# Loading of the two expert bias tables between the routing phase and the expert phase: separate semaphores, an earlier first load, and later waits on the Vector engine

A Trainium2 kernel in raw Bass, reviewed for correctness before it was run.

## The reference

~~~python
import numpy as np
import jax
import jax.numpy as jnp
def _softmax(x, axis=-1):
    return jax.nn.softmax(x, axis=axis)
def _gelu(x):
    return jax.nn.gelu(x, approximate=True)
def _silu(x):
    return jax.nn.silu(x)
def _sigmoid(x):
    return jax.nn.sigmoid(x)
def _layernorm(x, axis=-1, eps=1e-05):
    m = jnp.mean(x, axis=axis, keepdims=True)
    v = jnp.var(x, axis=axis, keepdims=True)
    return (x - m) / jnp.sqrt(v + eps)
def _scatter_add(tgt, idx, src, axis=0):
    return tgt.at[idx].add(src)
def _segment_sum(src, seg, n):
    return jax.ops.segment_sum(src, seg, n)
kernel_name = 'mk_gnn_ffn_d1_gnn_r8_df852d'
def setup_inputs(seed: int=0):
    np.random.seed(seed)
    _w = jnp.asarray
    def _rec_inputs():
        import jax
        import jax.numpy as jnp
        _gk = jax.random.key(seed)
        x = -0.0001884 + 1 * jax.random.normal(jax.random.fold_in(_gk, 1), (12500, 256), jnp.float32)
        _s = jax.random.randint(jax.random.fold_in(_gk, 2), (100000,), 0, 12500, jnp.int32)
        _d = jax.random.randint(jax.random.fold_in(_gk, 3), (100000,), 0, 12500, jnp.int32)
        _loop = jnp.arange(12500, dtype=jnp.int32)
        src = jnp.concatenate([_s, _d, _loop])
        dst = jnp.concatenate([_d, _s, _loop])
        _o = jnp.argsort(dst, stable=True)
        src = src[_o]
        dst = dst[_o]
        edge_weight = -0.000423496 + 0.100023 * jax.random.normal(jax.random.fold_in(_gk, 12), (212500,), jnp.float32)
        return (x, src, dst, edge_weight)
    x, src, dst, edge_weight = _rec_inputs()
    def _L0_gnn_setup():
        import jax, jax.numpy as jnp
        import numpy as np
        BLOCK_DIMS = [8] * 32
        def _mask_indices():
            d = sum(BLOCK_DIMS)
            mask = np.ones((d, d), dtype=np.int8)
            off = 0
            for b in BLOCK_DIMS:
                mask[off:off + b, off:off + b] = 0
                off += b
            rows, cols = np.nonzero(mask)
            return (d, rows.astype(np.int32), cols.astype(np.int32))
        key = jax.random.key(seed)
        k1, k2 = jax.random.split(key)
        d, rows, cols = _mask_indices()
        N = 62500
        X = jax.random.normal(k1, (N, d), dtype=jnp.float32)
        w_est = 0.1 * jax.random.normal(k2, (rows.shape[0],), dtype=jnp.float32)
        return {'X': X, 'w_est': w_est, 'rows': jnp.asarray(rows), 'cols': jnp.asarray(cols)}
    _L0_gnn_all = _L0_gnn_setup()
    _L0_gnn_in = {k: v for k, v in _L0_gnn_all.items() if k in ()}
    del _L0_gnn_all
    def _L0_ffn_setup():
        import jax, jax.numpy as jnp
        import numpy as np
        E = 8
        K = 2
        D = 256
        H = 512
        DOUT = 256
        EPS = 1e-05
        key = jax.random.key(seed)
        ks = jax.random.split(key, 9)
        s = 0.02
        return {'x': jax.random.normal(ks[0], (4, 1024, D), jnp.float32), 'gamma': 1.0 + 0.05 * jax.random.normal(ks[1], (D,), jnp.float32), 'beta': 0.05 * jax.random.normal(ks[2], (D,), jnp.float32), 'Wr': 0.01 * jax.random.normal(ks[3], (D, E), jnp.float32), 'br': jnp.zeros((E,), jnp.float32), 'W1': s * jax.random.normal(ks[4], (E, D, H), jnp.float32), 'b1': s * jax.random.normal(ks[5], (E, H), jnp.float32), 'W2': s * jax.random.normal(ks[6], (E, H, DOUT), jnp.float32), 'b2': s * jax.random.normal(ks[7], (E, DOUT), jnp.float32)}
    _L0_ffn_all = _L0_ffn_setup()
    _L0_ffn_in = {k: v for k, v in _L0_ffn_all.items() if k in ('gamma', 'beta', 'Wr', 'br', 'W1', 'b1', 'W2', 'b2')}
    del _L0_ffn_all
    return {'x': x, 'src': src, 'dst': dst, 'edge_weight': edge_weight, 'L0_ffn_gamma': _L0_ffn_in['gamma'], 'L0_ffn_beta': _L0_ffn_in['beta'], 'L0_ffn_Wr': _L0_ffn_in['Wr'], 'L0_ffn_br': _L0_ffn_in['br'], 'L0_ffn_W1': _L0_ffn_in['W1'], 'L0_ffn_b1': _L0_ffn_in['b1'], 'L0_ffn_W2': _L0_ffn_in['W2'], 'L0_ffn_b2': _L0_ffn_in['b2']}
def reference(x, src, dst, edge_weight, L0_ffn_gamma, L0_ffn_beta, L0_ffn_Wr, L0_ffn_br, L0_ffn_W1, L0_ffn_b1, L0_ffn_W2, L0_ffn_b2):
    import jax
    import jax.numpy as jnp
    def _L0_gnn_ref(X, w_est, rows, cols):
        import jax, jax.numpy as jnp
        import numpy as np
        BLOCK_DIMS = [8] * 32
        def _mask_indices():
            d = sum(BLOCK_DIMS)
            mask = np.ones((d, d), dtype=np.int8)
            off = 0
            for b in BLOCK_DIMS:
                mask[off:off + b, off:off + b] = 0
                off += b
            rows, cols = np.nonzero(mask)
            return (d, rows.astype(np.int32), cols.astype(np.int32))
        d = X.shape[1]
        W = jnp.zeros((d, d), dtype=X.dtype).at[rows, cols].set(w_est)
        return X @ W
    def _L0_ffn_ref(x, gamma, beta, Wr, br, W1, b1, W2, b2):
        import jax, jax.numpy as jnp
        import numpy as np
        E = 8
        K = 2
        D = 256
        H = 512
        DOUT = 256
        EPS = 1e-05
        mu = jnp.mean(x, axis=-1, keepdims=True)
        var = jnp.mean(jnp.square(x - mu), axis=-1, keepdims=True)
        xn = (x - mu) * jax.lax.rsqrt(var + EPS) * gamma + beta
        logits = jnp.einsum('bsd,de->bse', xn, Wr) + br
        top_vals, top_idx = jax.lax.top_k(logits, K)
        w = jax.nn.softmax(top_vals, axis=-1)
        w_full = jnp.einsum('bsk,bske->bse', w, jax.nn.one_hot(top_idx, E, dtype=w.dtype))
        y = jnp.zeros(x.shape[:-1] + (DOUT,), x.dtype)
        for e in range(E):
            h = jax.nn.gelu(jnp.einsum('bsd,dh->bsh', xn, W1[e]) + b1[e], approximate=False)
            y_e = jnp.einsum('bsh,hd->bsd', h, W2[e]) + b2[e]
            y = y + y_e * w_full[..., e, None]
        return y
    x = x + _L0_gnn_ref(_layernorm(x, axis=-1), edge_weight, src, dst)
    x = x + _L0_ffn_ref(_layernorm(x, axis=-1)[None], L0_ffn_gamma, L0_ffn_beta, L0_ffn_Wr, L0_ffn_br, L0_ffn_W1, L0_ffn_b1, L0_ffn_W2, L0_ffn_b2)[0]
    return x
_drawn_inputs = setup_inputs
def setup_inputs(seed=0):
    import zlib
    import numpy as np
    out = dict(_drawn_inputs(seed))
    spreads = {'L0_ffn_br': (0.0, 0.1)}
    factors = {'L0_ffn_gamma': 5.996, 'L0_ffn_beta': 5.055, 'L0_ffn_b1': 8.0, 'L0_ffn_b2': 4.26}
    for name, (base, spread) in spreads.items():
        noise = np.random.default_rng([zlib.crc32(name.encode()), seed]).standard_normal(out[name].shape)
        drawn = base * np.exp(spread * noise) if base else spread * noise
        out[name] = jnp.asarray(drawn.astype(out[name].dtype))
    for name, factor in factors.items():
        out[name] = (out[name] * factor).astype(out[name].dtype)
    return out
~~~

## The kernel before

This version passed the check below.

Parts that the change does not touch are left out, as marked.

~~~python
import numpy as np
import concourse.bass as bass
from concourse import mybir
from contextlib import ExitStack
F32 = mybir.dt.float32
F32R = mybir.dt.float32r
BF16 = mybir.dt.bfloat16
I32 = mybir.dt.int32
U32 = mybir.dt.uint32
ALU = mybir.AluOpType
ACT = mybir.ActivationFunctionType
AX = mybir.AxisListType
P = 128
N, D = 12500, 256
NEDGE = 212500
E, H = 8, 512
EPS = 1e-5
KD, KH = D // P, H // P
EROWS, ECOLS = 125, NEDGE // 125
EBLK = -(-ECOLS // P)
ELAST = ECOLS - (EBLK - 1) * P
HALF = 2
EARLY = 1
ROW0 = 9
PICK = 8
ROUNDS = -(-EBLK * EROWS // PICK)
G = 7
TILES = -(-N // P)
GROUPS = TILES // G
PARTS = ((0, 4), (4, G))
PAIRS = [(s, min(s + 2, G)) for s in range(0, G, 2)]
NP = len(PAIRS)
LAST = N - (TILES - 1) * P
CAP = (TILES + 1) * P
NT = 204
SPARE = NT - 2 * N // P
TABLE = NT + 4
SLOTS = E * CAP + SPARE * P
META = 4
ROW = D + META
OUT_ROWS = N + P
SB = 4
PIECES = E * KD
ZB = 4
# ... lines 45 to 52 left out
X_STEPS = 26
STATS_STEPS = 26
ROUTE_STEPS = 16
PLACE_STEPS = 10
# ... lines 57 to 74 left out
def build(nc, x, src, dst, edge_weight, gamma, beta, Wr, br, W1, b1, W2, b2, out):
    ctx = ExitStack()
    with ctx:
        def sb(name, shape, dt):
            return ctx.enter_context(nc.sbuf_tensor(name, shape, dt))
        def sem(name):
            return ctx.enter_context(nc.semaphore(name))
        slots = nc.dram_tensor("slots", [SLOTS, ROW], F32, kind="Internal").ap()
        b1_dram = nc.dram_tensor("b1_dram", [E, H], F32, kind="Internal").ap()
# ... lines 84 to 87 left out
        XG = G * D
# ... lines 89 to 101 left out
        ECT = EBLK * EROWS
# ... lines 103 to 117 left out
        EO = 4 * D + ZB * ROW
        ysb = [arena_s[:, EO + i * D:EO + (i + 1) * D] for i in range(2)]
        b1all = arena_x[:, 0:E * H].rearrange("p (e h) -> p e h", e=E)
        b2all = arena_z[:, 0:E * D].rearrange("p (e d) -> p e d", e=E)
        hact = [arena_z[:, E * D + i * H:E * D + (i + 1) * H] for i in range(2)]
        ysum = [arena_z[:, E * D + 2 * H + i * D:E * D + 2 * H + (i + 1) * D] for i in range(2)]
# ... lines 124 to 156 left out
        beaten = sb("beaten", [P, PICK], F32)
        alive = sb("alive", [P, PICK], F32)
        n_edge = sb("n_edge", [P, 1], F32)
        n_maxf = sb("n_maxf", [1, 1], F32)
        n_max = sb("n_max", [1, 1], I32)
        bn6 = sb("bn6", [P, 2, G, 6], F32)
        mv = sb("mv", [P, 2, G, 2], F32)
        var_u = sb("var_u", [P, 2, G], F32)
        rs_a = sb("rs_a", [P, 2, G], F32)
        rs = sb("rs", [P, 2, G], F32)
        shift = sb("shift", [P, 2, G], F32)
        lg = sb("lg", [P, G, E], F32)
        lg2 = sb("lg2", [P, G, E], F32)
        tmp8 = sb("tmp8", [P, G, E], F32)
        tmp8b = sb("tmp8b", [P, G, E], F32)
        oh = sb("oh", [P, 2, G, E], F32)
        best = sb("best", [P, 2, G], F32)
        which = sb("which", [P, 2, G], F32)
        chosen = sb("chosen", [P, E, G + 1], BF16)
        earlier = sb("earlier", [P, E, G + 1], BF16)
        running = sb("running", [P, E, G + 1], BF16)
        rowok = sb("rowok", [P, 1], F32)
        rank = sb("rank", [P, G, E], F32)
        gap = sb("gap", [P, G], F32)
        egap = sb("egap", [P, G], F32)
        esum = sb("esum", [P, G], F32)
        wtop = sb("wtop", [P, G], F32)
        wsec = sb("wsec", [P, G], F32)
        pos = [sb(f"pos{i}", [P, 2, G], U32) for i in range(2)]
        cnt = sb("cnt", [P, E], F32)
        cnt_i = sb("cnt_i", [P, E], I32)
        tiles_i = sb("tiles_i", [P, E], I32)
        tiles_f = sb("tiles_f", [P, E], F32)
        ends = sb("ends", [P, E], F32)
        jump = sb("jump", [P, E], F32)
        tile_e = sb("tile_e", [P, TABLE], F32)
        tile_i = sb("tile_i", [1, 2, TABLE], I32)
        tail_i = sb("tail_i", [1, E], I32)
        filler = sb("filler", [P, ROW], F32)
        xh = [sb(f"xh{i}", [P, D], F32R) for i in range(2)]
        xl = [sb(f"xl{i}", [P, D], F32R) for i in range(2)]
        hh = [sb(f"hh{i}", [P, H], F32R) for i in range(2)]
        hl = sb("hl", [P, H], F32R)
        second = [sb(f"second{i}", [P, 1], F32) for i in range(ZB)]
        ywt = [sb(f"ywt{i}", [P, 1], F32) for i in range(ZB)]
        yid = [sb(f"yid{i}", [P, 1], U32) for i in range(ZB)]
        psum = ctx.enter_context(nc.psum_tensor("psum", [P, 8, 512], F32))
        bank = [psum[:, i, :] for i in range(8)]
        s_const = sem("s_const")
        dve_passed = sem("dve_passed")
        pool_passed = sem("pool_passed")
        raw_in = sem("raw_in")
        small_in = sem("small_in")
        keys_ready = sem("keys_ready")
        score_zeroed = sem("score_zeroed")
        block_turned = sem("block_turned")
        block_out = sem("block_out")
        edge_step = sem("edge_step")
        n_edge_ready = sem("n_edge_ready")
        n_edge_turned = sem("n_edge_turned")
        n_max_ready = sem("n_max_ready")
        wanted_ready = sem("wanted_ready")
        weights_in = sem("weights_in")
        diag_ready = sem("diag_ready")
        rows_ready = sem("rows_ready")
        hot_ready = sem("hot_ready")
        new_ready = sem("new_ready")
        merged = sem("merged")
        table_ready = sem("table_ready")
        stage_in = [sem(f"stage_in{i}") for i in range(SB)]
        w_high = sem("w_high")
        w_product = sem("w_product")
        w_scaled = sem("w_scaled")
        w_low = sem("w_low")
        w_read = sem("w_read")
        bias_added = sem("bias_added")
        bias_out = sem("bias_out")
        bias_in = sem("bias_in")
        lbias_mm = sem("lbias_mm")
        lbias_ready = sem("lbias_ready")
        wrg_ready = sem("wrg_ready")
        scratch_ready = sem("scratch_ready")
        x_in = [[sem(f"x_in{i}_{h}") for h in range(2)] for i in range(2)]
        x1_out = [sem(f"x1_out{h}") for h in range(2)]
        stats_step = sem("stats_step")
        x_step = sem("x_step")
        x_scale_ready = sem("x_scale_ready")
        z_scale_ready = sem("z_scale_ready")
        xn_ready = sem("xn_ready")
        xT_mm = sem("xT_mm")
        xT_ready = sem("xT_ready")
        g_ready = sem("g_ready")
        g_added = sem("g_added")
        z_ready = sem("z_ready")
        zT_mm = sem("zT_mm")
        zT_ready = sem("zT_ready")
        logits_ready = sem("logits_ready")
        route_step = sem("route_step")
        place_step = sem("place_step")
        gap_ready = sem("gap_ready")
        egap_ready = sem("egap_ready")
        chosen_ready = sem("chosen_ready")
        rank_ready = sem("rank_ready")
        routed = sem("routed")
        sent = [sem(f"sent{i}") for i in range(2)]
        count_mm = sem("count_mm")
        count_step = sem("count_step")
        tables_ready = sem("tables_ready")
        filled = sem("filled")
        z_in = [sem(f"z_in{i}") for i in range(ZB)]
        zx_mm = sem("zx_mm")
        xh_ready = sem("xh_ready")
        xl_ready = sem("xl_ready")
        meta_step = sem("meta_step")
        meta_ready = sem("meta_ready")
        h_mm = sem("h_mm")
        h_added = sem("h_added")
        h_ready = sem("h_ready")
        hT_mm = sem("hT_mm")
        hh_ready = sem("hh_ready")
        hl_ready = sem("hl_ready")
        y_mm = sem("y_mm")
        y_added = sem("y_added")
        y_ready = [sem(f"y_ready{i}") for i in range(2)]
        y_out = [sem(f"y_out{i}") for i in range(2)]
        x_tiled = x[0:(TILES - 1) * P, :].rearrange("(n p) d -> p n d", p=P)
        out_tiled = out[0:(TILES - 1) * P, :].rearrange("(n p) d -> p n d", p=P)
        block = ctx.enter_context(nc.Block())
        @block.sync
        def _(sp):
            for i, a in enumerate((src, dst)):
                sp.dma_start(raw[i].bitcast(a.dtype), a.rearrange("(p c) -> p c", p=EROWS)).then_inc(raw_in, 16)
            sp.dma_start(wr[:, :, :], Wr.rearrange("(k p) e -> p k e", p=P)).then_inc(small_in, 16)
            with nc.allow_non_contiguous_dma(reason="two values a partition"):
                sp.dma_start(gam[:, :], gamma.rearrange("(k p) -> p k", p=P)).then_inc(small_in, 16)
                sp.dma_start(bet[:, :], beta.rearrange("(k p) -> p k", p=P)).then_inc(small_in, 16)
            sp.dma_start(brb[:, :], br.rearrange("(a e) -> a e", a=1).to_broadcast([P, E])).then_inc(small_in, 16)
            sp.dma_start(b1row[:, :], b1).then_inc(small_in, 16)
            sp.wait_ge(block_turned, EBLK)
            def load_x(g, b, h, full=True):
                lo, hi = PARTS[h]
                if full or h == 0:
                    sp.dma_start(xg[b][:, lo:hi, :], x_tiled[:, bass.ds(g * G + lo, hi - lo), :]).then_inc(x_in[b][h], 16)
                else:
                    sp.dma_start(xg[b][:, lo:hi - 1, :], x_tiled[:, g * G + lo:g * G + hi - 1, :]).then_inc(x_in[b][h], 16)
                    sp.dma_start(xg[b][0:LAST, G - 1, :], x[(TILES - 1) * P:N, :]).then_inc(x_in[b][h], 16)
            def turn_over(g, b, load=True, full=True):
                for h, (lo, hi) in enumerate(PARTS):
                    sp.wait_ge(g_added, NP * g + (hi + 1) // 2)
                    sp.dma_start(out_tiled[:, bass.ds(g * G + lo, hi - lo), :], x1g[:, lo:hi, :]).then_inc(x1_out[h], 16)
                    if load:
                        load_x(g + 2, b, h, full)
            w1_pieces = W1.rearrange("(i u) (k p) h -> i u k p h", u=2, p=P)
            w2_pieces = W2.rearrange("(i u) (k p) d -> i u k p d", u=2, p=P)
            def load_w1(i, b):
                before = SB * i + b + 1 - SB
                wait_from(sp, w_read, before)
                wait_from(sp, w_product, before)
                sp.dma_start(stage[b], w1_pieces[bass.ds(i, 1), b // 2, b % 2, :, :].rearrange("a p h -> p (a h)")).then_inc(stage_in[b], 16)
            for b in range(SB):
                load_w1(0, b)
            for h in range(2):
                load_x(0, 0, h)
            with sp.Fori(1, E // 2) as i:
                for b in range(SB):
                    load_w1(i, b)
            def load_w2(i, b):
                sp.dma_start(stage[b].rearrange("p (k d) -> p k d", k=2),
                             w2_pieces[bass.ds(i, 1), b // 2, 2 * (b % 2):2 * (b % 2) + 2, :, :].rearrange("a k p d -> p (a k) d")).then_inc(stage_in[b], 16)
            for b in range(SB):
                sp.wait_ge(w_read, PIECES - SB + b + 1)
                sp.wait_ge(w_product, PIECES - SB + b + 1)
                load_w2(0, b)
            def more_w2(lo, hi):
                with sp.Fori(lo, hi) as i:
                    for b in range(SB):
                        sp.wait_ge(w_low, PIECES + SB * (i - 1) + b + 1)
                        load_w2(i, b)
            more_w2(1, HALF)
            sp.wait_ge(table_ready, 1)
            for h in range(2):
                load_x(1, 1, h)
            more_w2(HALF, E // 2)
            sp.wait_ge(bias_added, 1)
            sp.dma_start(b1_dram, b1row[:, :]).then_inc(bias_out, 16)
            with sp.Fori(0, GROUPS // 2 - 2) as i:
                for u in range(2):
                    turn_over(2 * i + u, u)
            turn_over(GROUPS - 4, 0)
            turn_over(GROUPS - 3, 1, full=False)
            turn_over(GROUPS - 2, 0, load=False)
            lo, hi = PARTS[1]
            sp.wait_ge(g_added, NP * GROUPS)
            sp.dma_start(out_tiled[:, (GROUPS - 1) * G:(GROUPS - 1) * G + lo, :], x1g[:, 0:lo, :]).then_inc(x1_out[0], 16)
            sp.dma_start(out_tiled[:, (GROUPS - 1) * G + lo:TILES - 1, :], x1g[:, lo:G - 1, :]).then_inc(x1_out[1], 16)
            sp.dma_start(out[(TILES - 1) * P:N, :], x1g[0:LAST, G - 1, :]).then_inc(x1_out[1], 16)
            sp.wait_ge(s_const, 4)
            sp.dma_start(out[N:OUT_ROWS, :], filler[:, 0:D]).then_inc(filled, 16)
            sp.dma_start(slots[E * CAP:SLOTS, :].rearrange("(n p) d -> p n d", p=P),
                         filler[:, :].unsqueeze(1).to_broadcast([P, SPARE, ROW])).then_inc(filled, 16)
            sp.wait_ge(tables_ready, 1)
            for e in range(E):
                r = sp.value_load(tail_i[0:1, e:e + 1], min_val=0, max_val=E * CAP)
                sp.dma_start(slots[bass.ds(r, P), :], filler[:, :]).then_inc(filled, 16)
            sp.wait_ge(filled, 16 * (E + 2))
            for b in range(2):
                sp.wait_ge(sent[b], 16 * 2 * G * GROUPS // 2)
            for b in range(2):
                for h in range(2):
                    sp.wait_ge(x_in[b][h], 16 * GROUPS // 2 + 16 * (b + h == 2))
            sp.wait_ge(bias_out, 16)
            def load_z(i, u):
                r = sp.value_load(tile_i[0:1, 1, bass.ds(4 * i + u, 1)], min_val=0, max_val=SLOTS - P)
                sp.dma_start(zin[u % ZB][:, :], slots[bass.ds(r, P), :]).then_inc(z_in[u % ZB], 16)
            for h in range(2):
                sp.wait_ge(x1_out[h], 16 * (GROUPS + h))
            for u in range(ZB):
                load_z(0, u)
            sp.dma_start(b1all, b1_dram.rearrange("(a e) h -> a e h", a=1).to_broadcast([P, E, H])).then_inc(bias_in, 16)
            sp.dma_start(b2all, b2.rearrange("(a e) d -> a e d", a=1).to_broadcast([P, E, D])).then_inc(bias_in, 16)
            with sp.Fori(1, NT // ZB) as i:
                for u in range(ZB):
                    sp.wait_ge(zx_mm, ZB * i + u - 3)
                    sp.wait_ge(meta_ready, ZB * i + u - 3)
                    load_z(i, u)
        @block.gpsimd
        def _(pool):
            for i in range(EBLK):
                lo, hi = i * P, min((i + 1) * P, ECOLS)
                pool.iota(place_raw[:, lo:hi], pattern=[[0, hi - lo]], base=(ROW0 << 20) + (i << 16), channel_multiplier=1 << 20)
            pool.memset(filler[:, 0:D], 0.0)
            pool.memset(filler[:, D + 1:ROW], 0.0).then_inc(s_const, 1)
            pool.iota(filler[:, D:D + 1], pattern=[[0, 1]], base=N, channel_multiplier=1, allow_small_or_imprecise_dtypes=True)
            pool.memset(ident[:, :], 0.0).then_inc(s_const, 1)
            pool.memset(onesb[:, :], 1.0)
            pool.memset(before[:, :], 1.0).then_inc(s_const, 1)
            pool.wait_ge(s_const, 3)
            pool.affine_select(out=ident[:, :], in_=ident[:, :], compare_op=ALU.not_equal, fill=1.0,
                               base=0, pattern=[[-1, P]], channel_multiplier=1)
            pool.affine_select(out=before[:, :], in_=before[:, :], compare_op=ALU.is_gt, fill=0.0,
                               base=0, pattern=[[1, P]], channel_multiplier=-1)
            pool.memset(ones[:, :], 1.0)
            pool.memset(table[:, :, :], 0.0)
            pool.memset(bet_e[:, :, :, :], 0.0)
            pool.iota(first_no[:, :], pattern=[[0, 1]], base=1 - ROW0 * ECOLS, channel_multiplier=1, allow_small_or_imprecise_dtypes=True)
            pool.memset(score, 0.0).then_inc(score_zeroed, 1)
            pool.memset(running[:, :, 1:G + 1], 1.0)
            pool.memset(running[:, :, 0:1], 0.0)
            pool.memset(chosen[:, :, 0:1], 0.0)
            pool.memset(tile_e[:, :], 0.0)
            pool.iota(iota_d[:, :], pattern=[[1, D]], base=0, channel_multiplier=0, allow_small_or_imprecise_dtypes=True)
            pool.iota(iota_e[:, :], pattern=[[1, E]], base=0, channel_multiplier=0, allow_small_or_imprecise_dtypes=True)
            pool.iota(first_e[:, :], pattern=[[-1, E]], base=E, channel_multiplier=0, allow_small_or_imprecise_dtypes=True)
            pool.iota(base_e[:, :], pattern=[[CAP, E]], base=0, channel_multiplier=0, allow_small_or_imprecise_dtypes=True)
            pool.iota(rowok[:, :], pattern=[[0, 1]], base=0, channel_multiplier=1, allow_small_or_imprecise_dtypes=True)
            pool.iota(tok[:, :], pattern=[[P, G]], base=0, channel_multiplier=1, allow_small_or_imprecise_dtypes=True).then_inc(s_const, 1)
            def low(ready, c, target, full, high):
                wait_apart(pool, ready, c, pool_passed)
                pool.tensor_tensor(target, full, high, ALU.subtract).then_inc(w_low, 1)
            pool.wait_ge(block_turned, EBLK)
            pool.memset(table_id[:, :, :], 0.0).then_inc(scratch_ready, 1)
            def fetch(r):
                wait_apart(pool, wanted_ready, r + 1, pool_passed)
                for j in range(PICK):
                    pool.indirect_dma_start(pw[:, j:j + 1], None, edge_weight.rearrange("(n a) -> n a", a=1),
                                            bass.IndirectOffsetOnAxis(ap=wanted[:, j:j + 1], axis=0)).then_inc(weights_in, 16)
            fetch(0)
            with pool.Fori(0, E) as e:
                for k in range(KD):
                    wait_apart(pool, w_high, 2 * e + k + 1, pool_passed)
                    low(w_product, 2 * e + k + 1, w1l[:, bass.ds(e, 1), k, :].rearrange("p a h -> p (a h)"), scaled[k],
                        w1h[:, bass.ds(e, 1), k, :].rearrange("p a h -> p (a h)").bitcast(F32))
            with pool.Fori(0, E // 2) as i:
                for b in range(SB):
                    e, k = 2 * i + b // 2, b % 2
                    low(w_high, PIECES + SB * i + b + 1, w2l[:, bass.ds(e, 1), 2 * k:2 * k + 2, :].rearrange("p a k d -> p (a k d)"), stage[b],
                        w2h[:, bass.ds(e, 1), 2 * k:2 * k + 2, :].rearrange("p a k d -> p (a k d)").bitcast(F32))
            pool.wait_ge(n_max_ready, 1)
            most = pool.value_load(n_max[0:1, 0:1], min_val=0, max_val=ECT)
            with pool.If(most > PICK):
                with pool.Fori(1, ROUNDS) as r:
                    with pool.If(most > PICK * r):
                        fetch(r)
            def send(g, b, full=True):
                wait_apart(pool, routed, g + 1, pool_passed)
                for s in range(G):
                    n = P if full or s < G - 1 else LAST
                    for k in range(2):
                        pool.indirect_dma_start(slots[:, :], bass.IndirectOffsetOnAxis(ap=pos[b][0:n, k, s:s + 1], axis=0),
                                                zg[b][0:n, s, :], None).then_inc(sent[b], 16)
            with pool.Fori(0, GROUPS // 2 - 1) as i:
                for u in range(2):
                    send(2 * i + u, u)
            send(GROUPS - 2, 0)
            send(GROUPS - 1, 1, full=False)
            def scatter_add(i, u):
                b = u % 2
# ... lines 454 to 461 left out
            for h in range(2):
                pool.wait_ge(x1_out[h], 16 * (GROUPS + h))
            pool.wait_ge(filled, 16 * (E + 2))
            for u in range(ZB):
# ... lines 466 to 472 left out
        def _(pe):
# ... lines 474 to 572 left out
            group(1, 1, older=False)
            with pe.Fori(1, GROUPS // 2) as i:
                for u in range(2):
                    group(2 * i + u, u)
            group(GROUPS, 0, x_side=False)
            ranks(GROUPS - 1)
            pe.wait_ge(routed, GROUPS)
            nc.tensor.matmul(bank[6][:, 0:E], onesb[:, :], earlier[:, :, G], start=True, stop=True).then_inc(count_mm, 1)
            pe.wait_ge(tables_ready, 1)
# ... lines 582 to 637 left out
        def _(dve):
# ... lines 639 to 652 left out
            for k in range(KD):
                v.tensor_scalar(wrg[:, k, :], wr[:, k, :], gam[:, k:k + 1], None, ALU.mult)
                v.tensor_copy(bet_e[:, k, :, :].rearrange("p a b -> p (a b)")[:, 0:E * E:E + 1], bet[:, k:k + 1].to_broadcast([P, E]))
                last = v.tensor_scalar(betb[:, k, :], ones[:, :], bet[:, k:k + 1], None, ALU.mult)
            last.then_inc(wrg_ready, 1)
# ... lines 658 to 664 left out
            def over_tiles(a):
                return a.unsqueeze(1).to_broadcast([P, G, E])
            def over_experts(a):
                return a.unsqueeze(2).to_broadcast([P, G, E])
            def rsqrt(t, a):
                u, w, r = var_u[:, a, :], rs_a[:, a, :], rs[:, a, :]
# ... lines 671 to 688 left out
            def x_scales(g, b, loads=1, first=False):
                t = Steps(dve, x_step, X_STEPS * g)
                for s in range(G):
                    for h, (lo, hi) in enumerate(PARTS):
                        if s == lo:
                            dve.wait_ge(x_in[b][h], 8 * (g - b) + 16 * (loads if h == 1 else 1))
                    t.did(v.bn_stats(bn6[:, 1, s, :], xg[b][:, s, :]))
                    yield
# ... lines 697 to 710 left out
            def over_columns(a):
                return a.unsqueeze(2).to_broadcast([P, PICK, P])
            def pick_round(r, start, spare=iter(())):
                t = Steps(dve, edge_step, start)
# ... lines 715 to 725 left out
                t.wait(apart=dve_passed)
                t.did(v.tensor_tensor(diag_key, ident[:, :].unsqueeze(1).to_broadcast([P, PICK, P]), over_columns(pkey[:, :]), ALU.mult))
                v.tensor_tensor(diag_no, ident[:, :].unsqueeze(1).to_broadcast([P, PICK, P]), over_columns(number[:, :]), ALU.mult).then_inc(diag_ready, 1)
                t.did(v.match_replace(out=score, in_to_replace=top[:, :], in_values=score, imm_value=0.0))
                t.did(v.tensor_scalar(pki[:, :], pkey[:, :], 1.0, None, ALU.subtract))
# ... lines 731 to 896 left out
                for _ in rsqrt(t, 0):
                    fill(scales)
                    fill(router)
                t.wait()
                shifts(0, z_scale_ready)
                for _ in scales:
                    pass
                for _ in router:
                    pass
                assert t.n == STATS_STEPS, t.n
            group(0, 0, first=True)
            group(1, 1)
            with dve.Fori(1, GROUPS // 2 - 1) as i:
                for u in range(2):
                    group(2 * i + u, u)
            group(GROUPS - 2, 0, loads=2)
            group(GROUPS - 1, 1, last=True)
            for _ in place(GROUPS - 2, 0):
                pass
            for _ in route(GROUPS - 1, 1, full=False):
                pass
            for _ in place(GROUPS - 1, 1):
                pass
            t = Steps(dve, count_step, 0)
            dve.wait_ge(count_mm, 1)
            t.then(v.tensor_copy(cnt[:, :], bank[6][:, 0:E]))
            t.did(v.tensor_tensor(tail_i[:, :], cnt[0:1, :], base_e[0:1, :], ALU.add))
            t.then(v.tensor_scalar(cnt_i[:, :], cnt[:, :], float(P - 1), None, ALU.add))
            t.then(v.tensor_scalar(tiles_i[:, :], cnt_i[:, :], 7, None, ALU.arith_shift_right))
            t.then(v.tensor_copy(tiles_f[:, :], tiles_i[:, :]))
            t.did(v.tensor_tensor_scan(out=ends[:, :], data0=ones[:, 0:E], data1=tiles_f[:, :], initial=0.0, op0=ALU.mult, op1=ALU.add))
            t.did(v.tensor_scalar(jump[:, :], tiles_f[:, :], float(-P), float(CAP), ALU.mult, ALU.add))
            t.then(v.tensor_scalar(tile_row[:, :], iota_d[:, 0:TABLE], float(P), None, ALU.mult))
            for e in range(E):
                t.did(v.scalar_tensor_tensor(out=tile_e[:, :], in0=iota_d[:, 0:TABLE], scalar=ends[:, e:e + 1], in1=tile_e[:, :], op0=ALU.is_ge, op1=ALU.add))
                t.then(v.tensor_scalar(tmp_t[:, :], iota_d[:, 0:TABLE], ends[:, e:e + 1], jump[:, e:e + 1], ALU.is_ge, ALU.mult))
                t.then(v.tensor_tensor(tile_row[:, :], tile_row[:, :], tmp_t[:, :], ALU.add))
            v.tensor_scalar(tile_i[:, 0, :], tile_e[0:1, :], float(E - 1), None, ALU.min)
            v.tensor_copy(tile_i[:, 1, :], tile_row[0:1, :]).then_inc(tables_ready, 1)
            def meta(i, u):
                j, b = 4 * i + u, u % ZB
                z = zin[b]
                dve.wait_ge(z_in[b], 16 * (i + u // ZB) + 16)
                wait_from(dve, y_out[u % 2], 32 * i + 16 * (u // 2) - 16)
                v.tensor_scalar(second[b][:, :], z[:, D + 1:D + 2], tile_e[:, bass.ds(j, 1)], None, ALU.not_equal).then_inc(meta_step, 1)
                dve.wait_ge(meta_step, j + 1)
                v.tensor_copy(yid[b][:, :], z[:, D:D + 1])
                v.scalar_tensor_tensor(out=ywt[b][:, :], in0=second[b][:, :], scalar=z[:, D + 3:D + 4], in1=z[:, D + 2:D + 3],
                                       op0=ALU.mult, op1=ALU.add).then_inc(meta_ready, 1)
            def x_low(i, u):
                b = u % 2
                dve.wait_ge(xh_ready, 4 * i + u + 1)
                v.tensor_tensor(xl[b][:, :], bank[b][:, 0:D], xh[b][:, :].bitcast(F32), ALU.subtract).then_inc(xl_ready, 1)
            def h_low(i, u):
                j, b = 4 * i + u, u % 2
                dve.wait_ge(hh_ready, j + 1)
                wait_from(dve, y_mm, j)
                v.tensor_tensor(hl[:, :], bank[4 + b][:, :], hh[b][:, :].bitcast(F32), ALU.subtract).then_inc(hl_ready, 1)
            def h_bias(i, u, e):
                j, b = 4 * i + u, u % 2
                wait_from(dve, hT_mm, j - 1)
                dve.wait_ge(h_mm, j + 1)
                v.tensor_tensor(hact[b], bank[2 + b], b1all[:, bass.ds(e, 1), :].rearrange("p a h -> p (a h)"), ALU.add).then_inc(h_added, 1)
            def y_bias(i, u, e):
                j, b = 4 * i + u, u % 2
                wait_from(dve, y_ready[b], 2 * i + u // 2)
                dve.wait_ge(y_mm, j + 1)
                v.tensor_tensor(ysum[b], bank[6 + b][:, 0:D], b2all[:, bass.ds(e, 1), :].rearrange("p a d -> p (a d)"), ALU.add).then_inc(y_added, 1)
            def tile_step(i, u, es, left=4):
                if left > 3:
                    x_low(i, u + 3)
                if left > 2:
                    h_bias(i, u + 2, es[u + 2])
                if left > 1:
                    meta(i, u + 1)
                    h_low(i, u + 1)
                y_bias(i, u, es[u])
            dve.wait_ge(bias_in, 2 * 16)
            es = experts(nc, dve, tile_i[:, 0, :], 0)
            x_low(0, 0)
            x_low(0, 1)
            h_bias(0, 0, es[0])
            x_low(0, 2)
            h_bias(0, 1, es[1])
            meta(0, 0)
            h_low(0, 0)
            for u in range(4):
                tile_step(0, u, es)
            with dve.Fori(1, NT // 4 - 1) as i:
                es = experts(nc, dve, tile_i[:, 0, :], i)
                for u in range(4):
                    tile_step(i, u, es)
            es = experts(nc, dve, tile_i[:, 0, :], NT // 4 - 1)
            for u in range(4):
                tile_step(NT // 4 - 1, u, es, 4 - u)
        @block.scalar
        def _(act):
            def copy(out_, in_):
                return nc.scalar.activation(out_, in_, ACT.Copy)
            act.wait_ge(s_const, 4)
            act.wait_ge(score_zeroed, 1)
            tv = score.rearrange("p (b r) -> p b r", b=EBLK)
            for q in range(4):
                hi = min(4 * q + 4, EBLK)
                act.wait_ge(block_turned, hi)
                full = hi - 4 * q - (1 if q == 3 else 0)
                bv = bank[q].rearrange("p (b r) -> p b r", b=4)
                ins = copy(tv[:, 4 * q:4 * q + full, :], bv[:, 0:full, 0:EROWS])
                if q == 3:
                    ins = copy(tv[0:ELAST, EBLK - 1, :], bv[0:ELAST, full, 0:EROWS])
                ins.then_inc(block_out, 1)
            act.wait_ge(small_in, 80)
            def high1(i, b):
                e, k = 2 * i + b // 2, b % 2
                act.wait_ge(stage_in[b], 16 * i + 16)
                nc.scalar.activation(w1h[:, bass.ds(e, 1), k, :].rearrange("p a h -> p (a h)"), stage[b], ACT.Copy,
                                     scale=gam[:, k:k + 1]).then_inc(w_high, 1)
                wait_from(act, w_low, SB * i + b - 1)
                nc.scalar.activation(scaled[k], stage[b], ACT.Copy, scale=gam[:, k:k + 1]).then_inc(w_product, 1)
            for b in range(SB):
                high1(0, b)
            with act.Fori(1, E // 2) as i:
                for b in range(SB):
                    high1(i, b)
            def high2(lo, hi):
                with act.Fori(lo, hi) as i:
                    for b in range(SB):
                        e, k = 2 * i + b // 2, b % 2
                        act.wait_ge(stage_in[b], 16 * i + 16 * (PIECES // SB) + 16)
                        copy(w2h[:, bass.ds(e, 1), 2 * k:2 * k + 2, :].rearrange("p a k d -> p (a k d)"), stage[b]).then_inc(w_high, 1)
            high2(0, HALF)
            def x_norm(g, s, b):
                wait_from(act, xT_mm, NP * (g - 1) + s // 2 + 1)
                nc.scalar.activation(xn[:, s, :], xg[b][:, s, :], ACT.Identity, scale=rs[:, 1, s:s + 1],
                                     bias=shift[:, 1, s:s + 1]).then_inc(xn_ready, 1)
            def z_norm(g, s, b):
                nc.scalar.activation(zg[b][:, s, 0:D], x1g[:, s, :], ACT.Identity, scale=rs[:, 0, s:s + 1],
                                     bias=shift[:, 0, s:s + 1]).then_inc(z_ready, 1)
            def width(q):
                return (PAIRS[q][1] - PAIRS[q][0]) * D
            def x_copy(g, q):
                act.wait_ge(xT_mm, NP * g + q + 1)
                wait_from(act, g_ready, used(g, q))
                copy(xT[q % 2][:, 0:width(q)], bank[q % 2][:, 0:width(q)]).then_inc(xT_ready, 1)
            def z_copy(g, q):
                act.wait_ge(zT_mm, NP * g + q + 1)
                wait_from(act, logits_ready, used(g, q))
                copy(zT[q % 2][:, 0:width(q)], bank[4 + q % 2][:, 0:width(q)]).then_inc(zT_ready, 1)
            def exp_gap(g):
                act.wait_ge(gap_ready, g + 1)
                nc.scalar.activation(egap[:, :], gap[:, :], ACT.Exp).then_inc(egap_ready, 1)
            def group(g, b, x_side=True, z_side=True, older=True):
                if x_side:
                    act.wait_ge(x_scale_ready, g + 1)
                    for s in range(3):
                        x_norm(g, s, b)
                    x_copy(g, 0)
                    x_norm(g, 3, b)
                    x_norm(g, 4, b)
                    x_copy(g, 1)
                    x_norm(g, 5, b)
                    x_norm(g, 6, b)
                    x_copy(g, 2)
                if older:
# ... lines 1061 to 1083 left out
            group(3, 1)
            with act.Fori(2, GROUPS // 2) as i:
                for u in range(2):
                    group(2 * i + u, u)
            group(GROUPS, 0, x_side=False)
            exp_gap(GROUPS - 1)
            def x_high(i, u):
                j, b = 4 * i + u, u % 2
# ... lines 1092 to 1132 left out
_INS = ['x', 'src', 'dst', 'edge_weight', 'L0_ffn_gamma', 'L0_ffn_beta', 'L0_ffn_Wr', 'L0_ffn_br', 'L0_ffn_W1', 'L0_ffn_b1',
        'L0_ffn_W2', 'L0_ffn_b2']
def kernel(**inputs):
# ... lines 1136 to 1139 left out
    for name in _INS:
        a = np.ascontiguousarray(inputs[name])
        arrays[f"in_{name}_dram"] = a
        args.append(nc.dram_tensor(f"in_{name}_dram", a.shape, mybir.dt.from_np(a.dtype), kind="ExternalInput").ap())
    args.append(nc.dram_tensor("out_0_dram", (OUT_ROWS, D), F32, kind="ExternalOutput").ap())
# ... lines 1145 to 1148 left out
~~~

## The change

The broadcast of `b1` into `b1all` needs only `arena_x` to be free and `b1_dram` to be written, so it is issued as soon as the last group's additions are done. It then overlaps the routing tail, the filler stores and the scatter drain. The shared `bias_in` is split into `b1_in` and `b2_in`. The Vector engine waits for each table just before its first use, so the first expert lookups and `x_low` steps no longer wait for both broadcasts.

~~~diff
--- before.py
+++ after.py
@@ -230,9 +230,10 @@
         w_low = sem("w_low")
         w_read = sem("w_read")
         bias_added = sem("bias_added")
         bias_out = sem("bias_out")
-        bias_in = sem("bias_in")
+        b1_in = sem("b1_in")
+        b2_in = sem("b2_in")
         lbias_mm = sem("lbias_mm")
         lbias_ready = sem("lbias_ready")
         wrg_ready = sem("wrg_ready")
         scratch_ready = sem("scratch_ready")
@@ -349,8 +350,13 @@
             sp.wait_ge(g_added, NP * GROUPS)
             sp.dma_start(out_tiled[:, (GROUPS - 1) * G:(GROUPS - 1) * G + lo, :], x1g[:, 0:lo, :]).then_inc(x1_out[0], 16)
             sp.dma_start(out_tiled[:, (GROUPS - 1) * G + lo:TILES - 1, :], x1g[:, lo:G - 1, :]).then_inc(x1_out[1], 16)
             sp.dma_start(out[(TILES - 1) * P:N, :], x1g[0:LAST, G - 1, :]).then_inc(x1_out[1], 16)
+            for b in range(2):
+                for h in range(2):
+                    sp.wait_ge(x_in[b][h], 16 * GROUPS // 2 + 16 * (b + h == 2))
+            sp.wait_ge(bias_out, 16)
+            sp.dma_start(b1all, b1_dram.rearrange("(a e) h -> a e h", a=1).to_broadcast([P, E, H])).then_inc(b1_in, 16)
             sp.wait_ge(s_const, 4)
             sp.dma_start(out[N:OUT_ROWS, :], filler[:, 0:D]).then_inc(filled, 16)
             sp.dma_start(slots[E * CAP:SLOTS, :].rearrange("(n p) d -> p n d", p=P),
                          filler[:, :].unsqueeze(1).to_broadcast([P, SPARE, ROW])).then_inc(filled, 16)
@@ -360,21 +366,16 @@
                 sp.dma_start(slots[bass.ds(r, P), :], filler[:, :]).then_inc(filled, 16)
             sp.wait_ge(filled, 16 * (E + 2))
             for b in range(2):
                 sp.wait_ge(sent[b], 16 * 2 * G * GROUPS // 2)
-            for b in range(2):
-                for h in range(2):
-                    sp.wait_ge(x_in[b][h], 16 * GROUPS // 2 + 16 * (b + h == 2))
-            sp.wait_ge(bias_out, 16)
             def load_z(i, u):
                 r = sp.value_load(tile_i[0:1, 1, bass.ds(4 * i + u, 1)], min_val=0, max_val=SLOTS - P)
                 sp.dma_start(zin[u % ZB][:, :], slots[bass.ds(r, P), :]).then_inc(z_in[u % ZB], 16)
             for h in range(2):
                 sp.wait_ge(x1_out[h], 16 * (GROUPS + h))
             for u in range(ZB):
                 load_z(0, u)
-            sp.dma_start(b1all, b1_dram.rearrange("(a e) h -> a e h", a=1).to_broadcast([P, E, H])).then_inc(bias_in, 16)
-            sp.dma_start(b2all, b2.rearrange("(a e) d -> a e d", a=1).to_broadcast([P, E, D])).then_inc(bias_in, 16)
+            sp.dma_start(b2all, b2.rearrange("(a e) d -> a e d", a=1).to_broadcast([P, E, D])).then_inc(b2_in, 16)
             with sp.Fori(1, NT // ZB) as i:
                 for u in range(ZB):
                     sp.wait_ge(zx_mm, ZB * i + u - 3)
                     sp.wait_ge(meta_ready, ZB * i + u - 3)
@@ -970,17 +971,18 @@
                 if left > 1:
                     meta(i, u + 1)
                     h_low(i, u + 1)
                 y_bias(i, u, es[u])
-            dve.wait_ge(bias_in, 2 * 16)
             es = experts(nc, dve, tile_i[:, 0, :], 0)
             x_low(0, 0)
             x_low(0, 1)
+            dve.wait_ge(b1_in, 16)
             h_bias(0, 0, es[0])
             x_low(0, 2)
             h_bias(0, 1, es[1])
             meta(0, 0)
             h_low(0, 0)
+            dve.wait_ge(b2_in, 16)
             for u in range(4):
                 tile_step(0, u, es)
             with dve.Fori(1, NT // 4 - 1) as i:
                 es = experts(nc, dve, tile_i[:, 0, :], i)
~~~

## The check

The check is the build for the chip, then a run in the instruction-level simulator with its race detector on. The run must end, and the outputs must be finite and agree with the reference within bounds. The ways it can end:

A. it passes
B. a data race: two accesses to the same memory (SBUF, PSUM or DRAM) that nothing orders, a PSUM bank conflict among them
C. a semaphore race: a wait that different increments can meet, or an increment or clear that is not ordered with a wait and can change what the wait sees
D. deadlock or hang: instructions wait on each other for ever, whether the build finds the cycle, the simulator stops, or the run times out
E. NaN or inf turns up in an output or on the way
F. wrong values: finite, but they differ from the reference by more than the check allows
G. a read of memory that was never written or still holds another tile's data, or an access out of bounds
H. the build refuses the kernel: no space, an operand or instruction that the hardware rules do not allow, or a check of the builder such as low-precision accumulation
I. the chip stops the program with an error

## The review, before the run

**Counts.** `b1_in` and `b2_in` each get one DMA of 16 and are each waited for at 16. The moved `x_in` waits ask for 112, and for 128 where b = h = 1. Seven loads per buffer plus the one split load give exactly that. `bias_out` gets 16 once. No wait can be met by a different increment.

**Deadlock.** Before the new DMA, SP waits on `g_added`, `x_in` and `bias_out`, none of which needs anything SP issues later. On DVE, `x_low(0, 0)` and `x_low(0, 1)` already preceded `h_bias`, so moving the wait behind them creates no cycle.

**`hact` over `zg`.** `hact` and `ysum` lie in `arena_z`, where the outgoing scatters read. `b1_in` no longer implies `sent`. However, `h_bias` waits on `h_mm`, which follows `xh_ready`, `zx_mm` and `z_in`. SP issues `load_z` only after `sp.wait_ge(sent[b], ...)`. The order survives through that chain. `b2all` is still loaded after `sent`, and its first reader `y_bias` comes after `dve.wait_ge(b2_in, 16)`.

**`b1all` over `arena_x`.** The write now follows `g_added` at NP * GROUPS = 56, so every read of `xg` that feeds the sum has finished. `b1all` is 4096 columns wide and two x buffers of 1792 make 3584. The other 512 columns belong to something whose layout is not shown. If that is `xn`, it is dead by then. If it is `x1g` or a scratch such as `tile_row`, the early load collides with the last `x1_out` stores, `z_norm` or the count phase. The old position came after `x1_out` and `tables_ready`; the new one does not. This stays open.

**`tile_i`, the least trusted place.** DVE ends the count phase with
`v.tensor_scalar(tile_i[:, 0, :], tile_e[0:1, :], float(E - 1), None, ALU.min)` and
`v.tensor_copy(tile_i[:, 1, :], tile_row[0:1, :]).then_inc(tables_ready, 1)`.
Only function definitions follow, and then the first lookup `es = experts(nc, dve, tile_i[:, 0, :], 0)`, which reads row 0 of `tile_i` on the same engine.

Before the change, `dve.wait_ge(bias_in, 2 * 16)` stood between them. SP issued those DMAs only after `sp.wait_ge(tables_ready, 1)`. The bias wait therefore also proved that DVE's own writes to `tile_i` had landed.

The change removes that wait and puts `dve.wait_ge(b1_in, 16)` after the lookup. The b1 DMA is also now issued before SP waits for `tables_ready`, so even a `b1_in` wait moved above the lookup would not prove it. SP and PE still wait on `tables_ready` themselves; no visible DVE line does.

Program order is not enough. The Trainium skill's "VectorE: DVE Perf Modes" states that the drain between Vector operations does not make a same-engine read-after-write safe without a semaphore. Its PSUM page adds that the sequencer waits only for earlier instructions to be dispatched, not completed. A load into a register is exposed in just that way.

The kernel follows this rule elsewhere. `meta` waits on `meta_step` between writing and reading `second[b]`, and the count phase is chained through `t.then`. The read of `tile_i[0, 0, 0:4]` is left unordered with the `tensor_scalar` that writes it. A stale read would also give garbage expert numbers, since `tile_i` has no earlier visible write.

The helper `experts` is not shown, but its arguments include no semaphore, so a wait inside it is unlikely. Later trips are safe, because `x_low` waits on work that follows `tables_ready`.

**Safe.** Shapes, dtypes, access patterns and numerics are unchanged. One extra semaphore stays under the 256 on the core, of which some are reserved.

The repair is `dve.wait_ge(tables_ready, 1)` before the first `experts`.

Chances: A 0.11, B 0.78, C 0.02, D 0.02, E 0.01, F 0.02, G 0.03, H 0.005, I 0.005.

Forecast: B.

## The result

The version failed with a data race.

~~~text
RaceCondition: Single-core race (core 0)
READ(tile_i) without proper synchronization with prior op WRITE(tile_i) which is DVE instruction #1351, but this READ is only synchronized with DVE instructions through #1350.
Prior Instruction I-4281 : DVE TensorScalarPtr wait:S[count_step]>=32 out=[dt.int32@tile_i_set:[[416, 1], [1, 208]]] in=[dt.float32@tile_e_set:[[208, 1], [1, 208]], 7] op0=AluOpType.min reverse0=False op1=AluOpType.bypass reverse1=False apply_transpose=False is_tensor_scalar_addr=False is_scalar_tensor_tensor=False is_tensor_tensor_scan=False negate_second_output=False 
Current Instruction I-4291 : DVE TensorLoad out=[R[DVE_tmp_load_tile_i_4283], R[DVE_tmp_load_tile_i_4284], R[DVE_tmp_load_tile_i_4285], R[DVE_tmp_load_tile_i_4286], R[DVE_tmp_load_tile_i_4287], R[DVE_tmp_load_tile_i_4288], R[DVE_tmp_load_tile_i_4289], R[DVE_tmp_load_tile_i_4290]] in=[dt.int32@tile_i_set:[[416, 1], [1, 8]]] 
~~~

## The repair

A later version passed the same check. Against the failing version:

~~~diff
--- before.py
+++ after.py
@@ -966,18 +966,19 @@
             def tile_step(i, u, es, left=4):
                 if left > 3:
                     x_low(i, u + 3)
                 if left > 2:
                     h_bias(i, u + 2, es[u + 2])
                 if left > 1:
                     meta(i, u + 1)
                     h_low(i, u + 1)
                 y_bias(i, u, es[u])
+            dve.wait_ge(tables_ready, 1)
             es = experts(nc, dve, tile_i[:, 0, :], 0)
             x_low(0, 0)
             x_low(0, 1)
             dve.wait_ge(b1_in, 16)
             h_bias(0, 0, es[0])
             x_low(0, 2)
             h_bias(0, 1, es[1])
             meta(0, 0)
             h_low(0, 0)
~~~

## Why

The Vector engine (DVE) ends its count phase with two writes to `tile_i`:

`v.tensor_scalar(tile_i[:, 0, :], tile_e[0:1, :], float(E - 1), None, ALU.min)`
`v.tensor_copy(tile_i[:, 1, :], tile_row[0:1, :]).then_inc(tables_ready, 1)`

Only function definitions follow, and then `es = experts(nc, dve, tile_i[:, 0, :], 0)` loads expert numbers from row 0 into registers.

The message matches these lines. The prior instruction is the `min` into `tile_i`, and it waits for `count_step` >= 32. That number counts out from the code. There are 8 steps before the loop over experts: `cnt`, `tail_i`, `cnt_i`, `tiles_i`, `tiles_f`, `ends`, `jump` and `tile_row`. The loop adds 3 steps for each of 8 experts, which is 24, and 8 + 24 = 32.

DVE has therefore waited for everything up to the last `tile_row` addition. That fits "only synchronized with DVE instructions through #1350", with the `min` as #1351. The current instruction is a DVE TensorLoad of 8 int32 values from the start of `tile_i`, the row that the `min` writes.

Before the change, the order came from a wait that named neither `tile_i` nor `tables_ready`. DVE's `dve.wait_ge(bias_in, 2 * 16)` stood just before the lookup. SP started both bias loads only after `sp.wait_ge(tables_ready, 1)`. The chain was: `tile_i` written, `tables_ready`, SP, bias loads, `bias_in`, lookup.

The change cut that chain in two places:

- The wait was split, and both halves were put behind the lookup.
- The `b1all` load was moved ahead of SP's `tables_ready` wait, so `b1_in` would not carry the order even if DVE waited for it first.

`b2_in` still carries it, but it is waited for only after `h_low(0, 0)`.

The repair is one line, `dve.wait_ge(tables_ready, 1)`, directly before the first lookup. The increment is attached to the `tensor_copy` that follows the `min` on the same engine, and the passing run shows that the detector takes it as covering the `min` too. DVE waits on its own earlier increment, so the line adds no cycle. It restores the missing edge and does not hide the access from the checker.

Waiting for `b2_in` before the lookup should restore the order as well, at the cost of holding the first steps until the second table lands (not run).

The later lookups, inside the loop and after it, need no wait of their own. In code order they follow `dve.wait_ge(b2_in, 16)`, and that load is issued after `tables_ready`.

Nothing in the change had to be undone. The repair keeps the two semaphores, the moved `x_in` and `bias_out` waits, the early write of `b1all` over `arena_x` and the late bias waits, and that version passed.

The evidence does not show the body of `experts` or which value the simulator would have loaded. The detector stopped on the missing order, so no wrong output was observed.

## On a chip

Possibly: a stale load would give `experts` whatever `tile_i` held before, and that number selects the rows of `b1all` and `b2all`. The Trainium skill's "VectorE: DVE Perf Modes" reports stale same-engine reads without a semaphore, but says one intervening Vector operation removes them, and here the `tensor_copy` into row 1 lies between the write and the load. No case of a register load is reported there, so whether a chip would read stale data is not settled by anything shown.

## The review in hindsight

The review forecast B and named the right buffer, both instructions and the line of the later repair. The deciding step was to ask what else the removed wait had proved: "The bias wait therefore also proved that DVE's own writes to `tile_i` had landed." It also saw that the early `b1` load could no longer prove it.

There are two flaws. "A load into a register is exposed in just that way" goes further than its source. The sentence it rests on is about a semaphore increment on a sequencer instruction, and the Vector page adds that one intervening Vector operation removes the stale read in the cases it measured. Such an operation stands here, the `tensor_copy` into `tile_i[:, 1, :]`. That leaves the claim about a chip unproven, since no register load was measured, but does not touch the forecast about the detector.

The read was given as `tile_i[0, 0, 0:4]` although the helper is left out; the message shows 8 values.

The worry about `b1all` over `arena_x` was left open. The repaired version keeps that early load and passed.

## What to carry to other kernels

When a wait is removed, split or moved later, list everything its increment proved through the other engine, not only the data it is named after. Do the same when a DMA is issued earlier, because its completion no longer vouches for the waits it jumped over. Off TensorE, program order on one engine is no substitute: check that the reader of a value, a register load included, waits for a semaphore that its writer raises, or one raised by something shown to come after the writer's completion, or that an explicit drain of the engine stands between the two; an increment on a trailing nop alone does not show that.
